# A change to a kernel

A Trainium2 kernel in raw Bass. Each change is traced through the code before it is run; then its result is given, and at the end why.

## The inputs

From the reference program:

~~~python
kernel_name = 'mk_gnn_ffn_d4_gnn_r8_9f68f3'
~~~

The reference program's inputs, by name, type and shape:

~~~text
x: float32 [2500, 256]
src: int32 [80000]
dst: int32 [80000]
L0_gnn_W_l: float32 [256, 256]
L0_gnn_W_r: float32 [256, 256]
L0_gnn_b_r: float32 [256]
L0_ffn_Wr: float32 [256, 8]
L0_ffn_br: float32 [8]
L0_ffn_W1: float32 [8, 256, 512]
L0_ffn_b1: float32 [8, 512]
L0_ffn_W2: float32 [8, 512, 256]
L0_ffn_b2: float32 [8, 256]
L0_ffn_gamma: float32 [256]
L0_ffn_beta: float32 [256]
L1_gnn_W: float32 [256, 256]
L1_gnn_b: float32 [256]
L1_gnn_gamma: float32 [256]
L1_gnn_beta: float32 [256]
L1_ffn_router_w1: float32 [256, 128]
L1_ffn_router_b1: float32 [128]
L1_ffn_router_w2: float32 [128, 6]
L1_ffn_router_b2: float32 [6]
L1_ffn_expert_w1: float32 [6, 256, 256]
L1_ffn_expert_b1: float32 [6, 256]
L1_ffn_expert_w2: float32 [6, 256, 256]
L1_ffn_expert_b2: float32 [6, 256]
L1_ffn_expert_w3: float32 [6, 256, 256]
L1_ffn_expert_b3: float32 [6, 256]
L2_gnn_W1: float32 [256, 1024]
L2_gnn_b1: float32 [1024]
L2_gnn_W2: float32 [1024, 256]
L2_gnn_b2: float32 [256]
L2_ffn_gamma: float32 [256]
L2_ffn_beta: float32 [256]
L2_ffn_Wr: float32 [256, 8]
L2_ffn_br: float32 [8]
L2_ffn_W1: float32 [8, 256, 512]
L2_ffn_b1: float32 [8, 512]
L2_ffn_W2: float32 [8, 512, 256]
L2_ffn_b2: float32 [8, 256]
L3_gnn_W: float32 [256, 64]
L3_gnn_Wl: float32 [4, 64]
L3_gnn_Wr: float32 [4, 64]
L3_gnn_b: float32 [64]
L3_ffn_Wr: float32 [256, 8]
L3_ffn_br: float32 [8]
L3_ffn_W1: float32 [8, 256, 256]
L3_ffn_b1: float32 [8, 256]
L3_ffn_g1: float32 [8, 256]
L3_ffn_be1: float32 [8, 256]
L3_ffn_m1: float32 [8, 256]
L3_ffn_v1: float32 [8, 256]
L3_ffn_W2: float32 [8, 256, 256]
L3_ffn_b2: float32 [8, 256]
L3_ffn_g2: float32 [8, 256]
L3_ffn_be2: float32 [8, 256]
L3_ffn_m2: float32 [8, 256]
L3_ffn_v2: float32 [8, 256]
L3_ffn_Wo: float32 [8, 256, 256]
L3_ffn_bo: float32 [8, 256]
~~~

## The kernel

This version passes the check below. Parts that the changes do not touch are left out, as marked.

~~~python
from contextlib import ExitStack
import concourse.bass as bass
from concourse import mybir
F32 = mybir.dt.float32
F32R = mybir.dt.float32r
F16 = mybir.dt.float16
I32 = mybir.dt.int32
ALU = mybir.AluOpType
ACT = mybir.ActivationFunctionType
AX = mybir.AxisListType
P = 128
N = 2500
D = 256
DK = D // P
NT = -(-N // P)
NP = NT * P
BLK = 512
NB = NP // BLK
TB = BLK // P
# ... lines 20 to 47 left out
class Steps:
    def __init__(self, eng, sem, base=0):
        self.eng, self.sem, self.n = eng, sem, base
    def step(self, ins):
        ins.then_inc(self.sem, 1)
        self.n = self.n + 1
    def join(self, ins):
        self.step(ins)
        self.eng.wait_ge(self.sem, self.n)
# ... lines 57 to 63 left out
    sem = nc.alloc_semaphore
# ... lines 65 to 199 left out
def stats_steps(own, dve, st, mean, var, tmp, twice):
    own.step(dve.tensor_tensor(mean, st[:, :, 1], st[:, :, 4], ALU.add))
    own.step(dve.tensor_tensor(tmp, st[:, :, 1], st[:, :, 4], ALU.subtract))
    own.join(dve.tensor_tensor(var, st[:, :, 2], st[:, :, 5], ALU.add))
    own.step(dve.tensor_scalar(mean, mean, 0.5, None, ALU.mult))
    own.step(dve.tensor_scalar(var, var, 1.0 / D, None if twice else EPS, ALU.mult, *(() if twice else (ALU.add,))))
    own.join(dve.tensor_tensor(tmp, tmp, tmp, ALU.mult))
    own.join(dve.scalar_tensor_tensor(var, tmp, 0.25, var, ALU.mult, ALU.add))
    if twice:
        own.join(dve.tensor_scalar(var, var, 1.0 + EPS, EPS * EPS, ALU.mult, ALU.add))
def prepare(nc, m, mats, all_stored, ahead):
    sem = nc.alloc_semaphore
    dve_own, root, spread, diag, copied, topped, top_turned = (
        sem(f"deg_{s}") for s in ("dve", "root", "spread", "diag", "copied", "topped", "top_turned"))
    loaded, w_turned, w_copied = (sem(f"wturn_{s}") for s in ("loaded", "turned", "copied"))
    x_turned, x_copied, ahead_in = sem("x_turned"), sem("x_copied"), sem("first_block_in")
    consts, flagged, ranked, picked, numbered, indexed, fetched, kept, stored, written = (
        sem(f"spare_{s}") for s in ("consts", "flagged", "ranked", "picked", "numbered", "indexed", "fetched",
                                    "kept", "stored", "rows_written"))
# ... lines 219 to 275 left out
            def turn_x(n):
                b, k = divmod(n, DK)
                if n >= 4:
                    pe.wait_ge(x_copied, n - 3)
                for q in range(TB):
                    mm = pe.transpose(tps[:, n % 4, q * P:(q + 1) * P], m.xn[:, b * TB + q, k * P:(k + 1) * P], m.ident[:, :])
                mm.then_inc(x_turned, 1)
# ... lines 283 to 383 left out
    sem = nc.alloc_semaphore
    built, slot_free = sem("onehots_built"), sem("onehots_used")
    x_own, want_root, root = sem("x_stats"), sem("x_var"), sem("x_root")
    high_out, rest_mm, low_out = sem("high_copied"), sem("high_taken"), sem("low_copied")
    turned, row_out = sem("counts_turned"), sem("counts_copied")
    high_stored, low_stored, row_stored = ([sem(f"{n}_stored{u}") for u in range(2)] for n in ("high", "low", "row"))
# ... lines 390 to 575 left out
def phase_norm(nc, m, name, src, out, outT=None, gamma=None, beta=None, scale=None, finish=None, kept=None, twice=False,
               ahead=None):
    sem = nc.alloc_semaphore
    dve_own, want_root, root, rooted, normed, ready = (
        sem(f"{name}_{s}") for s in ("dve", "want_root", "root", "rooted", "normed", "ready"))
# ... lines 581 to 676 left out
def phase_gather(nc, m, name, y, kind, first, row=None, w=None, w_self=None, bias=None, gamma=None, beta=None, kept=None, ahead=None, bn=None):
    sem = nc.alloc_semaphore
# ... lines 679 to 682 left out
    with (
# ... lines 684 to 698 left out
        nc.psum_tensor(f"{name}_nps", [P, DK, BLK], F32) as nps,
# ... lines 700 to 707 left out
        TURN_AT = 18 if kind == "loop" else 14
        want_root, root, off_made, scaled, ready, turned, turned_out, affine_in, stored = (
            sem(f"{name}_{n}") for n in ("want_root", "root", "off_made", "scaled", "ready", "turned", "turned_out",
                                         "affine_in", "stored"))
# ... lines 712 to 881 left out
            def stats(b, i, src):
                cut = slice(b * TB, (b + 1) * TB)
                for t in range(b * TB, (b + 1) * TB):
                    own.step(dve.bn_stats(st[:, i, t, :], src[:, t, :]))
                dve.wait_ge(own.sem, own.n)
                mean, var, tmp = (stat[:, i, j, cut] for j in range(3))
                stats_steps(own, dve, st[:, i, cut, :], mean, var, tmp, False)
                dve.sem_inc(want_root, 1)
                dve.wait_ge(root, b * ROOTS + i + 1)
                own.join(dve.reciprocal(tmp, var))
                return mean, tmp
            def scale_x(b, i):
                for t in range(b * TB, (b + 1) * TB):
                    dve.tensor_scalar(x_out[:, t, :], m.x[:, t, :], stat[:, i, 0, t:t + 1], stat[:, i, 2, t:t + 1],
                                      ALU.subtract, ALU.mult).then_inc(ready, 1)
# ... lines 897 to 948 left out
def softmax_steps(own, dve, exp, lg, top, tmp, T, EX):
    def wide(a):
        return a.unsqueeze(2).to_broadcast([P, T, EX])
    own.join(dve.tensor_reduce(top, lg, AX.X, ALU.max))
    own.join(dve.tensor_tensor(lg, lg, wide(top), ALU.subtract))
    exp()
    own.join(dve.tensor_reduce(tmp, lg, AX.X, ALU.add))
    own.join(dve.reciprocal(tmp, tmp))
    own.join(dve.tensor_tensor(lg, lg, wide(tmp), ALU.mult))
# ... lines 958 to 983 left out
def weight_views(m, widths):
    flat, at, views = m.xn[:, :, :].rearrange("p t d -> p (t d)"), 0, []
    for w_in, w_out in zip([D] + widths, widths + [D]):
        size = 2 * (w_in // P) * w_out
        views.append(flat[:, at:at + size].rearrange("p (u k n) -> p u k n", u=2, k=w_in // P))
        at += size
    return views
def phase_routed(nc, m, name, kind, EX, wr, br, widths, mats, biases, bout, func, RB, held, wr1=None, br1=None):
    sem = nc.alloc_semaphore
    r = Mem()
    r.EX, r.RB, r.held, r.func, r.mats = EX, RB, held, func, mats
    r.NH = NH = len(widths)
    NL = NH + 1
    r.outs = outs = widths + [D]
# ... lines 998 to 1006 left out
    loaded, dve_own, want_exp, exped, logits, pe_hid, act_hid, consts = (
        sem(f"{name}_{s}") for s in ("loaded", "dve", "want_exp", "exped", "logits", "pe_hid", "act_hid", "consts"))
# ... lines 1009 to 1013 left out
    r.w_in = [[sem(f"{name}_w{i}_in{u}") for u in range(2)] for i in range(NL)]
    KR = 1 if kind == "mlp" else DK
# ... lines 1016 to 1021 left out
    with ExitStack() as ctx:
        sb = lambda n, shape, dt=F32: ctx.enter_context(nc.sbuf_tensor(f"{name}_{n}", shape, dt))
# ... lines 1024 to 1028 left out
        with ExitStack() as wctx:
# ... lines 1030 to 1033 left out
            with ExitStack() as rctx:
                rb = lambda n, shape, dt=F32: rctx.enter_context(nc.sbuf_tensor(f"{name}_{n}", shape, dt))
# ... lines 1036 to 1250 left out
def routed_blocks(nc, m, name, r, pair_w):
    sem = nc.alloc_semaphore
    EX, RT, RB, NBK, NH, FT, KT = r.EX, r.RT, r.RB, r.NBK, r.NH, r.FT, r.KT
    XB, YB = 4, 2
# ... lines 1255 to 1257 left out
    PARTS = ((0, 0), (0, 1), (1, 0))
    x_in, y_put = [sem(f"{name}_x_in{i}") for i in range(XB)], [sem(f"{name}_y_put{i}") for i in range(YB)]
    turned, x_high, x_low, y_mm, y_out = (sem(f"{name}_{s}") for s in ("turned", "x_high", "x_low", "y_mm", "y_out"))
    h_mm, h_act, h_low = ([sem(f"{name}_{s}{i}") for i in range(NH)] for s in ("h_mm", "h_act", "h_low"))
    w_high, w_low = ([sem(f"{name}_{s}{i}") for i in range(NH + 1)] for s in ("w_high", "w_low"))
# ... lines 1263 to 1276 left out
    with ExitStack() as ctx:
        sb = lambda n, shape, dt=F32: ctx.enter_context(nc.sbuf_tensor(f"{name}_{n}", shape, dt))
        x_parts = [sb(f"x_{s}", [P, 2, DK, RB], F32R) for s in ("high", "low")]
        h_parts = [[sb(f"h{i}_{s}", [P, 2, FT[i], RB], F32R) for s in ("high", "low")] for i in range(NH)]
# ... lines 1281 to 1286 left out
        x_rows, y_rows = sb("x_rows", [P, XB, RT, D]), sb("y_rows", [P, YB, RT, D])
# ... lines 1288 to 1290 left out
        y_ps = ctx.enter_context(nc.psum_tensor(f"{name}_yps", [P, 2, BLK // D, D], F32))
        with nc.Block() as block:
# ... lines 1293 to 1313 left out
            def _(pool):
# ... lines 1315 to 1326 left out
                ahead = NH + XB
# ... lines 1328 to 1335 left out
            def _(pe):
# ... lines 1337 to 1350 left out
                def layer(i, b):
                    src, low = (x_parts, x_low) if i == 0 else (h_parts[i - 1], h_low[i - 1])
# ... lines 1353 to 1410 left out
            def _(dve):
# ... lines 1412 to 1433 left out
                own = Steps(dve, own_sem)
                for b in range(HB):
# ... lines 1436 to 1443 left out
                    dve.sem_inc(summed[b], 1)
def phase_experts(nc, m, name, EX, func, widths, mats, biases, dest, picked=False, bn=None, loaded=0, dense=None, row=None):
    sem = nc.alloc_semaphore
# ... lines 1447 to 1449 left out
    NL = NH + 1
    YC, HC = TB + 1, FT[-1] + 1
    w_in = [sem(f"{name}_w_in{u}") for u in range(2)]
# ... lines 1453 to 1456 left out
    x_high, x_low = sem(f"{name}_x_high"), sem(f"{name}_x_low")
    w_high, w_low = ([sem(f"{name}_{s}{u}") for u in range(2)] for s in ("w_high", "w_low"))
    h_low = [sem(f"{name}_h{i}_low") for i in range(NH)]
    if picked:
        RX, wr, br, bout = picked
        r_loaded, r_dve, r_pe, want_exp, exped, mean_in, w_ready, w_turned, mixed, picks_made = (
            sem(f"{name}_{s}") for s in ("r_loaded", "r_dve", "r_pe", "want_exp", "exped", "mean_in", "w_ready", "w_turned",
                                         "mixed", "picks_made"))
    if dense:
        wr, br, bout = dense
# ... lines 1467 to 1472 stand in the diff
        xT_flat = m.xT[:, :, :].rearrange("p k n -> p (k n)")
        w_sb, h_sb, h_at = weight_views(m, widths), [], 0
        o_flat = m.o[:, :, :].rearrange("p t d -> p (t d)")
        h_home = o_flat if dense else xT_flat
# ... lines 1477 to 1481 left out
        x_parts = [sb(f"x_{s}", [P, DK, NP], F32R) for s in ("high", "low")]
        w_parts = [[sb(f"w{i}_{s}", [P, 2, KT[i], outs[i]], F32R) for s in ("high", "low")] for i in range(NL)]
        h_parts = [[sb(f"h{i}_{s}", [P, 2, FT[i], BLK], F32R) for s in ("high", "low")] for i in range(NH)]
        PARTS = ((0, 0), (0, 1), (1, 0))
        if picked:
            r = Mem()
            wr_sb, br_sb = sb("wr", [P, DK, RX]), sb("br", [P, RX])
            lg, wd, mean = sb("lg", [P, 1, RX]), sb("wd", [P, 1, RX]), sb("mean", [P, DK])
            spare = m.xn[:, :, :].rearrange("p t d -> p (t d)")[:, NT * D - 1024:]
            bo_sb, mean_w, w_row = spare[:, 0:D], spare[:, D:2 * D].rearrange("p (k n) -> p k n", k=DK), spare[:, 2 * D:2 * D + P]
            r.m1, r.i1, r.m2, r.i2, r.d, r.w1, r.w2, r.tmp = (
                sb(n, [P, 1])[:, :] for n in ("m1", "i1", "m2", "i2", "d", "rw1", "rw2", "tmp"))
            r.hot1, r.hot2, r.rest = (sb(n, [P, 1, RX])[:, :, :] for n in ("hot1", "hot2", "rest"))
# ... lines 1495 to 1500 stand in the diff
            return min(BLK, N - b * BLK)
        h_ps = [ctx.enter_context(nc.psum_tensor(f"{name}_hps{i}", [P, FT[i], BLK], F32)) for i in range(NH)]
# ... lines 1503 to 1511 stand in the diff
                e = e2 * 2 + u
                if picked:
                    e = eng.value_load(m.picks[0:1, u:u + 1], min_val=0, max_val=RX - 1)
                if not isinstance(e2, int) or e2:
                    eng.wait_ge(y_mm, (e - 1) * (NB * TB) + YC)
                if isinstance(e2, int) and not picked and u < loaded:
                    eng.sem_inc(w_in[u], 16 * NL)
                else:
                    for i in range(NL):
                        eng.dma_start(w_sb[i][:, u, :, :], mats[i](e)).then_inc(w_in[u], 16)
                if bn is None:
                    for i in range(NH):
                        eng.dma_start(b_sb[i][:, u, 0, :], biases[i](e), allow_slow_non_contiguous=True).then_inc(b_in[u], 16)
                else:
                    for i in range(NH):
                        eng.dma_start(b_sb[i][:, u, :, :], bn[i][:, :, ds(e * FT[i], FT[i])]).then_inc(b_in[u], 16)
        first_low = 1
        def low_weights(eng, e2, u, lo, hi=NL):
            eng.wait_ge(w_high[u], e2 * NL + hi)
            for i in range(lo, hi):
                eng.tensor_tensor(w_parts[i][1][:, u, :, :], w_sb[i][:, u, :, :], w_parts[i][0][:, u, :, :].bitcast(F32),
                                  ALU.subtract).then_inc(w_low[u], 1)
        @block.sync
        def _(sp):
            if picked:
                sp.dma_start(wr_sb[:, :, :], rows(wr)).then_inc(r_loaded, 16)
# ... lines 1538 to 1547 stand in the diff
                sp.dma_start(bo_sb[0:EX, :], bout).then_inc(bo_in, 16)
            if pairs > 1:
                with sp.Fori(1, pairs) as e2:
# ... lines 1551 to 1557 stand in the diff
                for b in range(NB):
                    xv = m.x[:, b * TB:(b + 1) * TB, :]
                    pool.tensor_tensor(xv, xv, row_sb[:, :].unsqueeze(1).to_broadcast([P, TB, D]), ALU.add)
            if pairs > 1:
                with pool.Fori(1, pairs) as e2:
                    for u in range(2):
                        low_weights(pool, e2, u, 0)
        @block.tensor
        def _(pe):
            def layer0(e2, v):
# ... lines 1568 to 1574 stand in the diff
                    pe.wait_ge(h_act[0], n * FT[0] + (f + 1))
                    for k in range(DK):
                        for j, (w, x) in enumerate(PARTS):
                            mm = pe.matmul(h_ps[0][:, f, 0:width(b)], w_parts[0][w][:, u, k, f * P:(f + 1) * P],
                                           x_parts[x][:, k, b * BLK:b * BLK + width(b)],
                                           start=(k == 0 and j == 0), stop=(k == DK - 1 and j == 2))
                    mm.then_inc(h_mm[0], 1)
# ... lines 1582 to 1587 stand in the diff
                    for k in range(FT[0]):
                        for j, (w, h) in enumerate(PARTS):
                            mm = pe.matmul(h_ps[1][:, f, 0:width(b)], w_parts[1][w][:, u, k, f * P:(f + 1) * P],
                                           h_parts[0][h][:, v % 2, k, 0:width(b)],
                                           start=(k == 0 and j == 0), stop=(k == FT[0] - 1 and j == 2))
                    mm.then_inc(h_mm[1], 1)
# ... lines 1594 to 1607 stand in the diff
                        for j, (h, w) in enumerate(PARTS):
                            mm = pe.matmul(y_ps[0:tokens, q, 0:D], h_parts[-1][h][:, v % 2, k, q * P:q * P + tokens],
# ... lines 1610 to 1624 stand in the diff
                mm.then_inc(wt_made, 1)
            def mix_biases(v):
                lo, hi = mixed_tiles(v)
                pe.wait_ge(w_turned, (hi - 1) // TB + 1)
                pe.wait_ge(bo_in, 16)
                for i in range(hi - lo):
                    mm = pe.matmul(y_ps[:, i, D:2 * D], wT[:, lo + i, :], bo_sb[0:EX, :], start=True, stop=True)
                mm.then_inc(mixed, 1)
            def pair(e2, more, routing=False):
                for v in range(per_pair):
                    if NH == 2:
# ... lines 1636 to 1641 stand in the diff
                        mix_biases(v)
                    if v + 1 < per_pair:
# ... lines 1644 to 1651 stand in the diff
                pe.wait_ge(r_loaded, 48)
                pe.wait_ge(mean_in, 1)
                for k in range(DK):
                    mm = pe.matmul(logits, mean_w[:, k, :], wr_sb[:, k, :], start=(k == 0), stop=(k == DK - 1))
                mm.then_inc(r_pe, 1)
                pe.wait_ge(w_ready, 1)
                pe.transpose(y_ps[0:RX, 1, D:D + P], wd[:, 0, :], m.ident[:, :]).then_inc(r_pe, 1)
                pe.wait_ge(w_turned, 1)
                pe.matmul(mix, w_row[0:RX, :], bo_sb[0:RX, :], start=True, stop=True).then_inc(mixed, 1)
# ... lines 1661 to 1666 stand in the diff
                    pair(0, True, True)
                with pe.Fori(1 if dense else 0, pairs - 1) as e2:
# ... lines 1669 to 1671 left out
        def _(act):
            for i in range(NH):
                act.sem_inc(h_act[i], FT[i])
            def hidden(i, e2, v):
# ... lines 1676 to 1683 left out
                for f in range(FT[i]):
                    act.wait_ge(h_mm[i], n * FT[i] + (f + 1 + (HC if i else 0)))
                    bias = b_sb[i][:, u, 0, f:f + 1]
                    scale = 1.0 if bn is None else b_sb[i][:, u, 1, f:f + 1]
                    act.wait_ge(h_low[i], n * FT[i] + (f + 1))
                    w = width(b)
                    act.activation(h_sb[i][:, f, 0:w], h_ps[i][:, f, 0:w], func, bias=bias, scale=scale)
                    act.activation(h_parts[i][0][:, v % 2, f, 0:w], h_ps[i][:, f, 0:w], func, bias=bias,
                                   scale=scale).then_inc(h_act[i], 1)
            def high_weights(e2, u):
                act.wait_ge(w_in[u], (e2 + 1) * (16 * NL))
                for i in range(NL):
# ... lines 1696 to 1701 stand in the diff
                act.activation(wT[:, b * TB:(b + 1) * TB, :].rearrange("p (a i) n -> p a (i n)", a=2),
                               y_ps[0:EX, 2:4, D:2 * D], ACT.Copy).then_inc(w_turned, 1)
            def pair(e2, more, routing=False):
# ... lines 1705 to 1719 stand in the diff
                        high_weights(e2 + 1, 0)
            if picked:
                act.activation(x_parts[0][:, 1, 0:N], m.xT[:, 1, 0:N], ACT.Copy, accum_out=mean[:, 1:2]).then_inc(x_high, 1)
                act.activation(x_parts[0][:, 0, 0:N], m.xT[:, 0, 0:N], ACT.Copy).then_inc(x_high, 1)
                for i, ap in enumerate((lg[:, :, :], lg[:, :, :], r.d)):
                    act.wait_ge(want_exp, i + 1)
# ... lines 1726 to 1740 stand in the diff
                with act.Fori(1 if dense else 0, pairs - 1) as e2:
                    pair(e2, True)
            pair(pairs - 1, False)
        @block.vector
        def _(dve):
            if not picked:
                dve.sem_inc(y_add, TB)
            for i in range(NH):
                dve.sem_inc(h_low[i], FT[i])
            own = Steps(dve, sem(f"{name}_dve"))
            if picked:
                r_own = Steps(dve, r_dve)
                asked = [0]
                def exp():
                    dve.sem_inc(want_exp, 1)
                    asked[0] += 1
                    dve.wait_ge(exped, asked[0])
                L, no = lg[:, :, :], m.expert_no[:, 0:1, 0:RX]
                r_own.join(dve.tensor_reduce(mean[:, 0:1], m.xT[:, 0, 0:N], AX.X, ALU.add))
                dve.wait_ge(x_high, 1)
                r_own.join(dve.tensor_scalar(mean[:, :], mean[:, :], 1.0 / N, None, ALU.mult))
                dve.tensor_copy(mean_w[:, :, :], mean[:, :].unsqueeze(2).to_broadcast([P, DK, P])).then_inc(mean_in, 1)
                dve.wait_ge(r_loaded, 48)
# ... lines 1764 to 1775 left out
                dve.sem_inc(picks_made, 1)
                top2_weights(r_own, dve, exp, r)
                r_own.step(dve.tensor_tensor(r.hot1, r.hot1, r.w1.unsqueeze(2).to_broadcast([P, 1, RX]), ALU.mult))
                r_own.step(dve.tensor_copy(m.pair_w[:, 0:1], r.w1))
                r_own.step(dve.tensor_copy(m.pair_w[:, 1:2], r.w2))
                r_own.join(dve.tensor_tensor(r.hot2, r.hot2, r.w2.unsqueeze(2).to_broadcast([P, 1, RX]), ALU.mult))
                dve.tensor_tensor(wd[:, :, :], r.hot1, r.hot2, ALU.add).then_inc(w_ready, 1)
                dve.wait_ge(x_high, 2)
            def x_rest(b):
# ... lines 1785 to 1811 stand in the diff
                d = dest[:, lo:hi, :]
                dve.tensor_tensor(d, y_ps[:, 0:hi - lo, D:2 * D], d, ALU.add).then_inc(added, 1)
                dve.wait_ge(added, v - MIX_AT[0] + 1)
            if picked:
                low_weights(dve, 0, 0, 0, first_low)
# ... lines 1817 to 1820 left out
                dve.sem_inc(y_add, TB)
            def low(i, e2, v):
                n = e2 * per_pair + v
                for f in range(FT[i]):
                    dve.wait_ge(h_act[i], (n + 1) * FT[i] + (f + 1))
                    w = width(v % NB)
                    dve.tensor_tensor(h_parts[i][1][:, v % 2, f, 0:w], h_sb[i][:, f, 0:w],
                                      h_parts[i][0][:, v % 2, f, 0:w].bitcast(F32), ALU.subtract).then_inc(h_low[i], 1)
            def pair(e2, more, routing=False):
                for v in range(per_pair):
                    u, b = v // NB, v % NB
                    n = e2 * per_pair + v
                    if routing and v in MIX_AT:
# ... lines 1834 to 1845 stand in the diff
                        tokens = min(P, width(b) - q * P)
                        if picked:
                            w = m.pair_w[0:tokens, u:u + 1]
                        elif dense:
                            w = m.wd[0:tokens, t, ds(e2 * 2 + u, 1)]
                        else:
                            w = m.ones[0:tokens, 0:1]
# ... lines 1853 to 1864 stand in the diff
    IT = H // GRP * NB
    QN = NT // 4
    RING, ARING, PARTS = 13, 4, 4
    first = N - (NT - 1) * P
    CAP = EXP_TOP - 3.0
    sem = nc.alloc_semaphore
    w_in, xl_mm, xl_out, el_mm, el_out, el_kept, xl_done, own_sem, consts = (
        sem(f"att_{n}") for n in ("w_in", "xl_mm", "xl_out", "el_mm", "el_out", "el_kept", "xl_done", "dve", "consts"))
    peaks, peaks_turned, peak_diag, peak_mm, picked, placed, spare_mm, ask, told = (
        sem(f"att_{n}") for n in ("peaks", "peaks_turned", "peak_diag", "peak_mm", "picked", "placed", "spare_mm", "ask",
                                  "told"))
    weighted, high_done, low_done = sem("att_weighted"), sem("att_high"), sem("att_low")
    masked, used, plain_a, used_plain, evicted, acc_read, fin_done, exp_done, tail = (
        sem(f"att_{n}") for n in ("masked", "mask_used", "plain_a", "plain_used", "evicted", "acc_read", "fin",
# ... lines 1879 to 1884 stand in the diff
            return ctx.enter_context(nc.sbuf_tensor(f"att_{n}", shape, dt))
        w_sb = sb("w", [P, DK, DO])
# ... lines 1887 to 1894 left out
        S = sb("masked", [P, RING, BLK], F32R)
        o, fin, neg = sb("o", [P, TB, GRP, DA]), sb("fin", [P, TB, GRP, DO]), sb("neg", [P, TB, GRP, DO])
        rs = sb("rs", [P, 2, TB, GRP])
        ps = ctx.enter_context(nc.psum_tensor("att_ps", [P, 8, BLK], F32))
# ... lines 1899 to 1906 left out
        at = NT * (2 * DA + H + DA)
# ... lines 1908 to 1920 left out
        with nc.Block() as block:
# ... lines 1922 to 1997 left out
            def _(dve):
# ... lines 1999 to 2024 left out
                top = ps[:, 1, 0:H]
# ... lines 2026 to 2042 left out
                def low(i):
# ... lines 2044 to 2053 left out
        with nc.Block() as block:
# ... lines 2055 to 2066 left out
            def _(dve):
# ... lines 2068 to 2079 left out
                def finish(it):
                    g, c = it // NB, it % NB
                    v = sums[:, it % 2, :, :, :]
                    pos = v[:, :, 1:GRP + 1, :]
                    every = v[:, :, 0, :].rearrange("p q (h w) -> p q h w", h=GRP)
                    sf = s_f[:, c * TB:(c + 1) * TB, g * GRP:(g + 1) * GRP]
                    ov = o[:, :, :, :]
                    dve.wait_ge(evicted, it * (GRP + 1) + GRP + 1)
                    own.join(dve.tensor_tensor(ov, pos[:, :, :, 0:DA], pos[:, :, :, DA:2 * DA], ALU.add))
                    yield
                    own.join(dve.tensor_tensor(ov, ov, pos[:, :, :, 2 * DA:3 * DA], ALU.subtract))
                    yield
                    own.join(dve.tensor_tensor(ov, ov, pos[:, :, :, 3 * DA:4 * DA], ALU.subtract))
                    yield
                    own.join(dve.tensor_tensor(ov, ov, every[:, :, :, 0:DA], ALU.add))
                    yield
                    own.join(dve.tensor_tensor(ov, ov, every[:, :, :, DA:2 * DA], ALU.add))
                    dve.sem_inc(acc_read, 1)
                    yield
                    own.join(dve.tensor_tensor(rs[:, 0, :, :], o[:, :, :, DO], sf, ALU.mult))
                    yield
                    own.join(dve.tensor_scalar(rs[:, 0, :, :], rs[:, 0, :, :], 1e-12, None, ALU.max))
                    yield
                    own.join(dve.reciprocal(rs[:, 1, :, :], rs[:, 0, :, :]))
                    yield
                    dve.tensor_tensor(rs[:, 1, :, :], rs[:, 1, :, :], sf, ALU.mult).then_inc(rs_made, 1)
                    yield
                    yield
                    dve.wait_ge(fin_scaled, (it + 1) * TB * GRP)
                    flat = fin[:, :, :, :].rearrange("p q h d -> p (q h) d")
                    dve.tensor_tensor(flat, flat, bias[:, :].unsqueeze(1).to_broadcast([P, TB * GRP, DO]),
                                      ALU.add).then_inc(fin_done, 1)
                    yield
                    xv = m.x[:, c * TB:(c + 1) * TB, g * GRP * DO:(g + 1) * GRP * DO]
                    by_row = lambda w: w[:, :, :, :].rearrange("p q h d -> p q (h d)")
                    dve.wait_ge(exp_done, it + 1)
                    own.join(dve.scalar_tensor_tensor(xv, by_row(neg), 1.0, xv, ALU.min, ALU.add))
                    yield
                    own.join(dve.scalar_tensor_tensor(xv, by_row(fin), 0.0, xv, ALU.max, ALU.add))
                for it in range(IT):
                    steps = finish(it - 1) if it else iter(())
                    for u in range(1, GRP + 1):
                        for t in range(NT):
                            mask(it, u, t)
                            if (u - 1) * NT + t >= 8 and t % 2:
# ... lines 2125 to 2132 stand in the diff
                    n = it * (GRP + 1) + u
                    if u == 0:
# ... lines 2135 to 2137 left out
                    else:
                        act.wait_ge(used, it * GRP * NT + u * NT)
                    banks = ps[:, n % 2 * TB:(n % 2 + 1) * TB, :]
                    if u == 0:
                        act.activation(sums[:, it % 2, :, u, :], banks[:, :, 0:PW], ACT.Copy).then_inc(evicted, 1)
                        return
                    h = it // NB * GRP + u - 1
                    for q in range(TB):
                        t = it % NB * TB + q
                        act.activation(sums[:, it % 2, q, u, 0:2 * DA], banks[:, q, 0:2 * DA], ACT.Copy,
                                       scale=s_g[:, t, h:h + 1])
                    act.activation(sums[:, it % 2, :, u, 2 * DA:PW], banks[:, :, 2 * DA:PW], ACT.Copy).then_inc(evicted, 1)
                def exps(it):
                    act.wait_ge(rs_made, it + 1)
                    for q in range(TB):
                        for u in range(GRP):
                            act.activation(fin[:, q, u, :], o[:, q, u, 0:DO], ACT.Copy,
                                           scale=rs[:, 1, q, u:u + 1]).then_inc(fin_scaled, 1)
                    act.wait_ge(fin_done, it + 1)
                    act.activation(neg[:, :, :, :], fin[:, :, :, :], ACT.Exp).then_inc(exp_done, 1)
                for it in range(IT):
                    for t in range(NT):
# ... lines 2160 to 2163 left out
                        act.activation(plain[:, n % ARING, :], A[:, t, :], ACT.Copy).then_inc(plain_a, 1)
# ... lines 2165 to 2168 left out
                        exps(it - 1)
                    for u in range(1, GRP):
# ... lines 2171 to 2176 stand in the diff
                    n = it * (GRP + 1) + u
                    if n >= 2 and t == 0:
# ... lines 2179 to 2203 left out
def phase_store(nc, m, out):
    stored = nc.alloc_semaphore("stored")
# ... lines 2206 to 2212 left out
def program(nc, i, out, upto=99):
# ... lines 2214 to 2217 left out
    with ExitStack() as ctx:
        def sb(name, shape, dt=F32):
            return ctx.enter_context(nc.sbuf_tensor(name, shape, dt))
        m.x = sb("x_tok", [P, NT, D])
        m.xT = sb("x_feat", [P, DK, NP])
        m.ident, m.ones = sb("ident", [P, P]), sb("ones", [P, P])
# ... lines 2224 to 2229 left out
        m.deg_part = sb("deg_part", [P, NT, NT // 4])
        m.has_low = sb("has_low", [1, 1], I32)
        m.deg, m.inv_count, m.dinv_loop, m.dinv = (sb(n, [P, NT]) for n in ("deg", "inv_count", "dinv_loop", "dinv"))
# ... lines 2233 to 2238 stand in the diff
        def token_tiles(name):
            tiles = ctx.enter_context(ExitStack())
            m.xn, m.o = (tiles.enter_context(nc.sbuf_tensor(f"{name}_tok", [P, NT, D], F32)) for name in (f"{name}xn", f"{name}o"))
            return tiles
        turned = ctx.enter_context(ExitStack())
        m.wl, m.wr, m.wg = (turned.enter_context(nc.sbuf_tensor(n, [P, DK, D], F32)) for n in ("wl_t", "wr_t", "wg_t"))
# ... lines 2245 to 2268 left out
        mats3 = expert_mats(i["L3_ffn_W1"], i["L3_ffn_W2"], i["L3_ffn_Wo"])
# ... lines 2270 to 2273 left out
        phases = [
# ... lines 2275 to 2277 left out
            lambda: phase_experts(nc, m, "e0", 2, ACT.Gelu, [FH], expert_mats(i["L0_ffn_W1"], i["L0_ffn_W2"]),
                                  expert_bias(i["L0_ffn_b1"]), m.o,
                                  picked=(8, i["L0_ffn_Wr"], i["L0_ffn_br"], i["L0_ffn_b2"]), row=i["L0_ffn_beta"]),
# ... lines 2281 to 2289 left out
            lambda: phase_gather(nc, m, "g2", m.xn, "keep", first, i["L2_gnn_b2"],
                                 ahead=lambda: [(v[:, u, :, :], w(u)) for v, w in zip(weight_views(m, [FH]), mats2) for u in range(2)],
                                 bn=(vectors, constants)),
            lambda: phase_experts(nc, m, "e2", 2, ACT.Gelu, [FH],
                                  mats2, [lambda e: per_partition(i["L2_gnn_b1"][e * FH:(e + 1) * FH])], m.x, loaded=2),
            lambda: phase_norm(nc, m, "n8", m.x, m.o, m.xT, gamma=i["L2_ffn_gamma"], beta=i["L2_ffn_beta"], kept=m.xn_rows,
                               twice=True),
            lambda: without_tiles("e3", phase_routed, "e3", "top", 8, i["L2_ffn_Wr"], i["L2_ffn_br"], [FH],
# ... lines 2298 to 2307 stand in the diff
            if phase is drop_turned:
                phase()
# ... lines 2310 to 2313 left out
def kernel(**inputs):
# ... lines 2315 to 2320 left out
    for name, value in inputs.items():
        a = _np.ascontiguousarray(value)
        arrays[f"in_{name}"] = a
        views[name] = nc.dram_tensor(f"in_{name}", a.shape, _mybir.dt.from_np(a.dtype), kind="ExternalInput").ap()
# ... lines 2325 to 2328 left out
~~~

## The check

Each version is built for the chip and then run in the instruction-level simulator with its race detector on. The run must end, and the outputs must be finite and agree with the reference within bounds. A version can fail by a data race, a semaphore race, a deadlock, NaN or inf, wrong values, a read of memory that it has not written, or a refusal by the build. The simulator fills memory that was never written with NaN and refuses most reads of bytes that still belong to an earlier tile. The race detector takes semaphore waits and drains, with what follows from them, as order. Queue order serves between TensorE's matmuls and transposes, except in the row-tile case below; on another engine it does not order a compute instruction's write after an earlier compute instruction's read, whatever the distance. It also counts as data races, when nothing orders them, two engines on one PSUM bank and 32-partition quadrant, reads included; two matmuls from different row tiles of one tiling mode into one bank and quadrant; and two Pool instructions in which different Q7 cores both read or both write the same 16 partitions, the cores being counted from each operand's start partition. A wait on an engine's compute instruction covers its earlier compute instructions. Most reads of SBUF or PSUM bytes last written under another tensor's name are refused, padding included.

## Change 1, to the kernel above

~~~diff
--- before.py
+++ after.py
@@ -1467,6 +1467,9 @@
         r_loaded, r_dve, logits_made, want_exp, exped, w_ready, wt_made, w_turned, mixed, added, bo_in, logits_read = (
             sem(f"{name}_{s}") for s in ("r_loaded", "r_dve", "logits", "want_exp", "exped", "w_ready", "wt_made", "w_turned",
                                          "mixed", "added", "bo_in", "logits_read"))
+        x_scaled, x_turned, x_dve, wr_high, wr_low = (
+            sem(f"{name}_{s}") for s in ("x_scaled", "x_turned", "x_dve", "wr_high", "wr_low"))
+        want_root, root = sem(f"{name}_want_root"), sem(f"{name}_root")
     with ExitStack() as ctx:
         sb = lambda n, shape, dt=F32: ctx.enter_context(nc.sbuf_tensor(f"{name}_{n}", shape, dt))
         outs = widths + [D]
@@ -1495,6 +1498,10 @@
         if dense:
             wr_sb, br_sb, bo_sb = sb("wr", [P, DK, EX]), sb("br", [P, EX]), sb("bo", [P, D])
             lg, top, tmp = sb("lg", [P, NT, EX]), sb("top", [P, NT]), sb("tmp", [P, NT])
+            wr_parts = [sb(f"wr_{s}", [P, DK, EX], F32R) for s in ("high", "low")]
+            used = sum(2 * (w_in // P) * w_out for w_in, w_out in zip([D] + widths, outs))
+            x_rows = m.xn[:, :, :].rearrange("p t d -> p (t d)")[:, used:used + 2 * TB * D].rearrange("p (b q d) -> p b q d", b=2, q=TB)
+            ROUTED = ((0, 2 * TB, TB - 1), (2 * TB, NT, 1))
             wT = o_flat[0:EX, NP:2 * NP].rearrange("p (t n) -> p t n", t=NT)
         row_sb, row_in = sb("row", [P, D]) if row is not None else None, sem(f"{name}_row_in")
         def width(b):
@@ -1503,9 +1510,14 @@
         y_ps = ctx.enter_context(nc.psum_tensor(f"{name}_yps", [P, TB, BLK], F32))
         block = ctx.enter_context(nc.Block())
         per_pair = 2 * NB
-        TURN_AT, MIX_AT = range(1, NB + 1), range(2, 9)
+        TURN_AT, MIX_AT = range(1, NB + 1), range(3, per_pair)
         def mixed_tiles(v):
-            return (2 * (v - 2), 2 * (v - 1)) if v <= NB else (8 + 4 * (v - 6), 12 + 4 * (v - 6))
+            return (2 * (v - 3), 2 * (v - 2)) if v <= NB else (6 + 4 * (v - 6), min(NT, 10 + 4 * (v - 6)))
+        def turned_x(b):
+            at = D if b == 1 else 0
+            return y_ps[:, :, at:at + D].rearrange("p q (k n) -> p q k n", k=DK)
+        def x_part(i, b):
+            return x_parts[i][:, :, b * BLK:(b + 1) * BLK].rearrange("p k (q n) -> p q k n", q=TB)
         pairs = EX // 2
         def load_pair(eng, e2):
             for u in range(2):
@@ -1538,10 +1550,10 @@
                 sp.dma_start(br_sb[:, :], br.partition_broadcast(P)).then_inc(r_loaded, 16)
                 sp.dma_start(bo_sb[0:RX, :], bout).then_inc(r_loaded, 16)
                 sp.wait_ge(picks_made, 1)
+            load_pair(sp, 0)
             if dense:
                 sp.dma_start(wr_sb[:, :, :], rows(wr)).then_inc(r_loaded, 16)
                 sp.dma_start(br_sb[:, :], br.partition_broadcast(P)).then_inc(r_loaded, 16)
-            load_pair(sp, 0)
             if row is not None:
                 sp.dma_start(row_sb[:, :], row.partition_broadcast(P)).then_inc(row_in, 16)
             if dense:
@@ -1551,7 +1563,8 @@
                     load_pair(sp, e2)
         @block.gpsimd
         def _(pool):
-            low_weights(pool, 0, 0, first_low)
+            if not dense:
+                low_weights(pool, 0, 0, first_low)
             low_weights(pool, 0, 1, 0)
             if row is not None:
                 pool.wait_ge(row_in, 16)
@@ -1568,7 +1581,7 @@
                 u, b = v // NB, v % NB
                 n = e2 * per_pair + v
                 if b == 0:
-                    pe.wait_ge(w_low[u], (e2 + 1) * NL)
+                    pe.wait_ge(w_low[u], e2 * NL + (1 if dense else NL))
                 if u == 0:
                     pe.wait_ge(x_low, b + 1)
                 for f in range(FT[0]):
@@ -1582,6 +1595,8 @@
             def layer1(e2, v):
                 u, b = v // NB, v % NB
                 n = e2 * per_pair + v
+                if dense and b == 0:
+                    pe.wait_ge(w_low[u], e2 * NL + 2)
                 pe.wait_ge(h_low[0], (n + 2) * FT[0])
                 for f in range(FT[1]):
                     pe.wait_ge(h_act[1], n * FT[1] + (f + 1))
@@ -1594,14 +1609,18 @@
             def last(e2, v, routing=False):
                 u, b = v // NB, v % NB
                 n = e2 * per_pair + v
+                if dense and b == 0:
+                    pe.wait_ge(w_low[u], e2 * NL + NL)
                 pe.wait_ge(h_low[-1], (n + 2) * FT[-1])
+                if routing and v + 2 < NB:
+                    pe.wait_ge(x_low, v + 3)
                 for q in range(TB):
                     if routing and v in MIX_AT and q == 0:
                         pe.wait_ge(added, v - MIX_AT[0] + 1)
                     if routing and v in TURN_AT and q == 2:
                         pe.wait_ge(w_turned, v)
-                    if routing and v == 0 and q == TB - 1:
-                        pe.wait_ge(logits_read, 1)
+                    if routing and v in (0, 2) and q == ROUTED[v // 2][2]:
+                        pe.wait_ge(logits_read, v // 2 + 1)
                     tokens = min(P, width(b) - q * P)
                     pe.wait_ge(y_add, n * TB + (q + 1))
                     for k in range(FT[-1]):
@@ -1610,15 +1629,26 @@
                                            w_parts[-1][w][:, u, k, :],
                                            start=(k == 0 and j == 0), stop=(k == FT[-1] - 1 and j == 2))
                     mm.then_inc(y_mm, 1)
-            def logits():
-                pe.wait_ge(r_loaded, 32)
-                for t in range(NT):
+            def logits(i):
+                lo, hi, q = ROUTED[i]
+                pe.wait_ge(wr_low, 1)
+                pe.wait_ge(x_low, -(-hi // TB))
+                for t in range(lo, hi):
                     for k in range(DK):
-                        mm = pe.matmul(y_ps[:, TB - 1, D + t * EX:D + (t + 1) * EX], m.xT[:, k, t * P:(t + 1) * P],
-                                       wr_sb[:, k, :], start=(k == 0), stop=(k == DK - 1))
+                        for j, (w, x) in enumerate(PARTS):
+                            mm = pe.matmul(y_ps[:, q, D + (t - lo) * EX:D + (t - lo + 1) * EX],
+                                           x_parts[x][:, k, t * P:(t + 1) * P], wr_parts[w][:, k, :],
+                                           start=(k == 0 and j == 0), stop=(k == DK - 1 and j == 2))
                 mm.then_inc(logits_made, 1)
+            def turn_x(b):
+                pe.wait_ge(x_scaled, b + 1)
+                out = turned_x(b)
+                for q in range(TB):
+                    for k in range(DK):
+                        mm = pe.transpose(out[:, q, k, :], x_rows[:, b % 2, q, k * P:(k + 1) * P], m.ident[:, :])
+                mm.then_inc(x_turned, 1)
             def turn_weights(b):
-                pe.wait_ge(w_ready, 1)
+                pe.wait_ge(w_ready, 1 if b < 2 else 2)
                 for q in range(TB):
                     mm = pe.transpose(y_ps[0:EX, 2 + q // 2, D + q % 2 * P:D + (q % 2 + 1) * P], m.wd[:, b * TB + q, 0:EX],
                                       m.ident[:, :])
@@ -1636,6 +1666,8 @@
                         layer1(e2, v)
                     if routing and v:
                         pe.wait_ge(y_add, v * TB + TB)
+                    if routing and v + 2 < NB:
+                        turn_x(v + 2)
                     if routing and v in TURN_AT:
                         turn_weights(v - 1)
                     if routing and v in MIX_AT:
@@ -1644,8 +1676,8 @@
                         layer0(e2, v + 1)
                     elif more:
                         layer0(e2 + 1, 0)
-                    if routing and v == 0:
-                        logits()
+                    if routing and v in (0, 2):
+                        logits(v // 2)
                     last(e2, v, routing)
             if picked:
                 logits, mix = y_ps[:, 0, D:D + RX], y_ps[:, 2, D:2 * D]
@@ -1661,6 +1693,9 @@
             pe.sem_inc(y_mm, YC)
             if NH == 2:
                 pe.sem_inc(h_mm[1], HC)
+            if dense:
+                turn_x(0)
+                turn_x(1)
             layer0(0, 0)
             if pairs > 1:
                 if dense:
@@ -1696,6 +1731,10 @@
                     act.activation(w_parts[i][0][:, u, :, :], w_sb[i][:, u, :, :], ACT.Copy).then_inc(w_high[u], 1)
             def high_x(b):
                 cut = slice(b * BLK, (b + 1) * BLK)
+                if dense:
+                    act.wait_ge(x_turned, b + 1)
+                    act.activation(x_part(0, b), turned_x(b), ACT.Copy).then_inc(x_high, 1)
+                    return
                 act.activation(x_parts[0][:, :, cut], m.xT[:, :, cut], ACT.Copy).then_inc(x_high, 1)
             def turned_weights(b):
                 act.wait_ge(wt_made, b + 1)
@@ -1705,15 +1744,18 @@
                 for v in range(per_pair):
                     if NH == 2:
                         hidden(1, e2, v)
+                    if routing and v + 2 < NB:
+                        high_x(v + 2)
                     if routing and v in TURN_AT:
                         turned_weights(v - 1)
                     if v + 1 < per_pair:
                         hidden(0, e2, v + 1)
                     elif more:
                         hidden(0, e2 + 1, 0)
-                    if routing and v == 0:
-                        act.wait_ge(want_exp, 1)
-                        act.activation(lg[:, :, :], lg[:, :, :], ACT.Exp).then_inc(exped, 1)
+                    if routing and v in (0, 2):
+                        lo, hi, _q = ROUTED[v // 2]
+                        act.wait_ge(want_exp, v // 2 + 1)
+                        act.activation(lg[:, lo:hi, :], lg[:, lo:hi, :], ACT.Exp).then_inc(exped, 1)
                     if v == 1:
                         high_weights(e2, 1)
                     elif v == NB + 1 and more:
@@ -1726,15 +1768,23 @@
                     act.activation(ap, ap, ACT.Exp).then_inc(exped, 1)
                 act.wait_ge(r_pe, 2)
                 act.activation(w_row[0:RX, :], y_ps[0:RX, 1, D:D + P], ACT.Copy).then_inc(w_turned, 1)
-            if not picked:
+            if dense:
+                high_x(0)
+                high_x(1)
+            elif not picked:
                 high_x(0)
             high_weights(0, 0)
-            if not picked:
+            if dense:
+                act.wait_ge(r_loaded, 32)
+                act.activation(wr_parts[0][:, :, :], wr_sb[:, :, :], ACT.Copy).then_inc(wr_high, 1)
+            elif not picked:
                 for b in range(1, NB):
                     high_x(b)
             if not dense:
                 act.wait_ge(x_low, NB)
             hidden(0, 0, 0)
+            if dense:
+                tail_root(act, m, want_root, root, NT - TB, NT)
             if pairs > 1:
                 if dense:
                     pair(0, True, True)
@@ -1785,27 +1835,57 @@
                 cut = slice(b * BLK, b * BLK + (width(b) if picked else BLK))
                 if not picked:
                     dve.wait_ge(x_high, b + 1)
+                if dense:
+                    dve.tensor_tensor(x_part(1, b), turned_x(b), x_part(0, b).bitcast(F32), ALU.subtract).then_inc(x_low, 1)
+                    return
                 dve.tensor_tensor(x_parts[1][:, :, cut], m.xT[:, :, cut], x_parts[0][:, :, cut].bitcast(F32),
                                   ALU.subtract).then_inc(x_low, 1)
-            if not picked:
+            def scale_x(b):
+                if b >= 2:
+                    dve.wait_ge(x_turned, b - 1)
+                for q in range(TB):
+                    t = b * TB + q
+                    ins = dve.tensor_scalar(x_rows[:, b % 2, q, :], m.x[:, t, :], m.tail_stat[:, 0, t:t + 1],
+                                            m.tail_stat[:, 3, t:t + 1], ALU.subtract, ALU.mult)
+                ins.then_inc(x_scaled, 1)
+            def last_stats():
+                x_own = Steps(dve, x_dve)
+                for t in range(NT - TB, NT):
+                    x_own.step(dve.bn_stats(m.tail_st[:, t, :], m.x[:, t, :]))
+                dve.wait_ge(x_dve, x_own.n)
+                tail_norm(x_own, dve, m, want_root, root, NT - TB, NT)
+            if dense:
+                scale_x(0)
+                scale_x(1)
                 x_rest(0)
-                low_weights(dve, 0, 0, 0, first_low)
-            for b in range(0 if picked else 1, NB):
-                x_rest(b)
-            def route():
-                L = lg[:, :, :]
-                r_own = Steps(dve, r_dve)
+                x_rest(1)
+                for i in range(NL):
+                    low_weights(dve, 0, 0, i, i + 1)
+                scale_x(2)
+                dve.wait_ge(wr_high, 1)
+                dve.tensor_tensor(wr_parts[1][:, :, :], wr_sb[:, :, :], wr_parts[0][:, :, :].bitcast(F32),
+                                  ALU.subtract).then_inc(wr_low, 1)
+            else:
+                if not picked:
+                    x_rest(0)
+                    low_weights(dve, 0, 0, 0, first_low)
+                for b in range(0 if picked else 1, NB):
+                    x_rest(b)
+            r_own = Steps(dve, r_dve) if dense else None
+            def route(i):
+                lo, hi, q = ROUTED[i]
+                L, T = lg[:, lo:hi, :], hi - lo
                 def exp():
                     dve.sem_inc(want_exp, 1)
-                    dve.wait_ge(exped, 1)
+                    dve.wait_ge(exped, i + 1)
                 dve.wait_ge(r_loaded, 32)
-                dve.wait_ge(logits_made, 1)
-                dve.tensor_tensor(L, y_ps[:, TB - 1, D:D + NT * EX].rearrange("p (t e) -> p t e", e=EX),
-                                  br_sb[:, :].unsqueeze(1).to_broadcast([P, NT, EX]), ALU.add).then_inc(logits_read, 1)
-                dve.wait_ge(logits_read, 1)
-                softmax_steps(r_own, dve, exp, L, top[:, :], tmp[:, :], NT, EX)
-                dve.tensor_copy(m.wd[:, :, :], L).then_inc(w_ready, 1)
-                dve.wait_ge(w_ready, 1)
+                dve.wait_ge(logits_made, i + 1)
+                dve.tensor_tensor(L, y_ps[:, q, D:D + T * EX].rearrange("p (t e) -> p t e", e=EX),
+                                  br_sb[:, :].unsqueeze(1).to_broadcast([P, T, EX]), ALU.add).then_inc(logits_read, 1)
+                dve.wait_ge(logits_read, i + 1)
+                softmax_steps(r_own, dve, exp, L, top[:, lo:hi], tmp[:, lo:hi], T, EX)
+                dve.tensor_copy(m.wd[:, lo:hi, :], L).then_inc(w_ready, 1)
+                dve.wait_ge(w_ready, i + 1)
             def add_biases(v):
                 lo, hi = mixed_tiles(v)
                 dve.wait_ge(mixed, v - MIX_AT[0] + 1)
@@ -1834,12 +1914,16 @@
                         add_biases(v)
                     if NH == 2:
                         low(1, e2, v)
+                    if routing and v + 2 < NB:
+                        x_rest(v + 2)
+                        if v + 3 < NB:
+                            scale_x(v + 3)
                     if v + 1 < per_pair:
                         low(0, e2, v + 1)
                     elif more:
                         low(0, e2 + 1, 0)
-                    if routing and v == 0:
-                        route()
+                    if routing and v in (0, 2):
+                        route(v // 2)
                     for q in range(TB):
                         t = b * TB + q
                         dve.wait_ge(y_mm, n * TB + (q + 1 + YC))
@@ -1853,12 +1937,24 @@
                         dve.scalar_tensor_tensor(dest[0:tokens, t, :], y_ps[0:tokens, q, 0:D], w, dest[0:tokens, t, :], ALU.mult,
                                                  ALU.add).then_inc(y_add, 1)
             low(0, 0, 0)
+            if dense:
+                last_stats()
             if pairs > 1:
                 if dense:
                     pair(0, True, True)
                 with dve.Fori(1 if dense else 0, pairs - 1) as e2:
                     pair(e2, True)
             pair(pairs - 1, False)
+def tail_norm(own, dve, m, want_root, root, lo, hi):
+    mean, var, tmp, scale = (m.tail_stat[:, i, lo:hi] for i in range(4))
+    stats_steps(own, dve, m.tail_st[:, lo:hi, :], mean, var, tmp, False)
+    dve.sem_inc(want_root, 1)
+    dve.wait_ge(root, 1)
+    own.join(dve.reciprocal(scale, var))
+def tail_root(act, m, want_root, root, lo, hi):
+    var = m.tail_stat[:, 1, lo:hi]
+    act.wait_ge(want_root, 1)
+    act.activation(var, var, ACT.Sqrt).then_inc(root, 1)
 def phase_attention(nc, m, W, Wl, Wr, b):
     H = HEADS
     GRP = 2
@@ -1879,6 +1975,7 @@
                                   "exp", "tail"))
     a_in = [sem(f"att_a_in{i}") for i in range(4)]
     rs_made, fin_scaled = sem("att_rs_made"), sem("att_fin_scaled")
+    want_root, root = sem("att_want_root"), sem("att_root")
     el_in = [sem(f"att_el_in{i}") for i in range(2)]
     with ExitStack() as ctx:
         def sb(n, shape, dt=F32):
@@ -2125,8 +2222,17 @@
                                 next(steps, None)
                     for _s in steps:
                         pass
-                for _s in finish(IT - 1):
-                    pass
+                def stats(lo, hi):
+                    for t in range(lo, hi):
+                        own.step(dve.bn_stats(m.tail_st[:, t, :], m.x[:, t, :]))
+                EARLY = (NB - 1) * TB
+                stats(0, 9)
+                for i, _s in enumerate(finish(IT - 1)):
+                    if i == 9:
+                        stats(9, EARLY)
+                    if i == 11:
+                        dve.wait_ge(own.sem, own.n)
+                        tail_norm(own, dve, m, want_root, root, 0, EARLY)
             @block.scalar
             def _(act):
                 def evict(it, u):
@@ -2171,6 +2277,7 @@
                         evict(it, u)
                 evict(IT - 1, GRP)
                 exps(IT - 1)
+                tail_root(act, m, want_root, root, 0, (NB - 1) * TB)
             @block.tensor
             def _(pe):
                 def product(it, u, t):
@@ -2233,6 +2340,7 @@
         m.dinv_row = sb("dinv_row", [P, NP])
         m.edge_col = m.dinv_row[:, 0:2 * NCOLP].bitcast(F16).rearrange("p (i c d) -> p i c d", i=2, d=2)
         m.wd = sb("route_w", [P, NT, 8])
+        m.tail_st, m.tail_stat = m.wd[:, :, 0:6], m.deg_part[:, :, 0:4].rearrange("p t j -> p j t")
         m.pair_w = sb("pair_w", [P, 2])
         m.spare_col = sb("spare_col", [P, NT])
         m.picks = sb("picks", [1, 2], I32)
@@ -2298,10 +2406,9 @@
                                   [i["L2_ffn_W1"], i["L2_ffn_W2"]], [i["L2_ffn_b1"]], i["L2_ffn_b2"], ACT.Gelu, BLK // 2, True),
             lambda: phase_norm(nc, m, "n9", m.x, m.xn, m.xT),
             lambda: without_tiles("a3", phase_attention, i["L3_gnn_W"], i["L3_gnn_Wl"], i["L3_gnn_Wr"], i["L3_gnn_b"]),
-            lambda: phase_norm(nc, m, "n10", m.x, m.o, m.xT, ahead=[(v[:, 0, :, :], w(0)) for v, w in zip(weight_views(m, [256, 256]), mats3)]),
             lambda: phase_experts(nc, m, "e4", 8, ACT.Relu, [256, 256],
                                   mats3,
-                                  [i["L3_ffn_b1"], i["L3_ffn_b2"]], m.x, loaded=1, dense=(i["L3_ffn_Wr"], i["L3_ffn_br"], i["L3_ffn_bo"]),
+                                  [i["L3_ffn_b1"], i["L3_ffn_b2"]], m.x, dense=(i["L3_ffn_Wr"], i["L3_ffn_br"], i["L3_ffn_bo"]),
                                   bn=constants),
         ]
         for phase in phases[:upto]:
~~~

### Trace

1. The hunks, in order.
- Phase setup adds semaphores `x_scaled`, `x_turned`, `x_dve`, `wr_high`, `wr_low`, `want_root`, `root`.
- SBUF setup adds `wr_parts`, the view `x_rows` in the tail of `m.xn`, and `ROUTED`.
- Block setup moves `MIX_AT` to 3..9, changes `mixed_tiles`, and adds `turned_x` (four banks of `y_ps`) and `x_part`.
- SP loads weights before the router. Pool drops dense weight 0 of u=0.
- PE gets finer `w_low` waits, `logits(i)` in two parts, and `turn_x(b)`.
- ACT `high_x` reads `turned_x(b)`. The exp is split, the router high part is made, and `tail_root` is called.
- DVE gets `scale_x`, `last_stats`, `route(i)`, and `x_rest` from PSUM.
- Helpers `tail_norm` and `tail_root` are new. Attention computes statistics for tiles 0..15.
- `m.tail_st` aliases `m.wd`, and `m.tail_stat` aliases `m.deg_part`. Phase n10 and its preload go away.

2. Constants: NT=20, NB=5, TB=4, DK=2, per_pair=10, FT=[2,2], NL=3, EX=8. `y_ps` is [P,4,512] fp32, four banks. Each `h_ps` takes two, so all eight banks are in use.

3. Does `x_rows` overlap the weights? `used` = 3·2·2·256 = 3072, and the view takes 2·4·256 = 2048, ending at 5120 = NT·D. It fits exactly. `h_home` lies in `m.o`, and `wT` in the second half of `o_flat`, so neither meets it. Closed.

4. Statistics. The last `finish` in attention touches only c=4, tiles 16..19. `stats(0, 9)` and `stats(9, 16)` read tiles 0..15, whose last writes were joined in the previous `finish` calls. `tail_norm` waits on `root`, and ACT supplies it after `exps(IT - 1)`. Tiles 16..19 get theirs in `last_stats`, before `scale_x(4)` at v=1. `route(0)` writes `m.wd[:, 0:8]` at v=0, and `last_stats` uses tiles 16..19. `route(1)` comes at v=2, after the statistics of the tail were joined. `scale_x(b)` reads `m.x` tiles before the pair adds into them: at v=0 tiles 0..3 are written, while tiles 16..19 remain to be scaled. Closed.

5. Can the start deadlock? DVE `scale_x(0)`, `scale_x(1)` wait for nothing. PE `turn_x(0)`, `turn_x(1)` wait `x_scaled` 1 and 2. ACT `high_x(0)`, `high_x(1)` wait `x_turned` 1 and 2. DVE `x_rest` waits `x_high`. `high_weights(0, 0)` waits `w_in[0]` 48, and SP now loads all three matrices, because `loaded` is 0. DVE makes three low parts of u=0, which Pool no longer makes. PE `layer0(0, 0)` needs `w_low[0]` ≥ 1. No cycle.

6. PSUM at the start. `turned_x(b)` is `y_ps[:, :, at:at + D]` with `at = D if b == 1 else 0`. So b=0 uses columns 0..255 of all four banks and b=1 uses columns 256..511 of the same four banks. The bytes are disjoint, but the banks and quadrants are not. Is there order between PE writing b=1 and ACT reading b=0?
- PE: `turn_x(0)` ends with `mm.then_inc(x_turned, 1)`, then `turn_x(1)` waits only `pe.wait_ge(x_scaled, b + 1)`, value 2.
- DVE raises `x_scaled` to 2 in `scale_x(1)`. That precedes `x_rest(0)` and has no wait, since `if b >= 2:` skips it.
- ACT: `act.wait_ge(x_turned, b + 1)` with value 1, then `activation(x_part(0, 0), turned_x(0), ...)` over all four banks.
No wait of PE depends on `x_high` or `x_low` before `turn_x(1)`, and no wait of ACT's first read needs `x_turned` 2. The write and the read are unordered on banks 0..3, all quadrants. The Trainium skill's PSUM page says such pairs raise a collision at disjoint columns too. This is a data race under the stated rule.

7. The readers make a second pair. DVE `x_rest(0)` waits `x_high` ≥ 1 and reads `turned_x(0)`. ACT `high_x(1)` waits `x_turned` ≥ 2 and reads `turned_x(1)` in the same banks. Nothing links them, and reads against reads count. DVE `x_rest(0)` is also free against PE `turn_x(1)`.

8. Does `turn_x(2)`, at v=0, collide with the earlier reads? It waits `x_scaled` 3, raised by `scale_x(2)`, issued after `x_rest(1)`. A wait on a DVE compute instruction covers the earlier ones, and `x_rest(1)` waited `x_high` 2, which covers ACT. Closed, so the missing order is specific to blocks 0 and 1.

9. v=0 after `turn_x(2)`. PE issues `layer0(0, 1)` with `x_low` ≥ 2, then `logits(0)`. That has `ROUTED[0] = (0, 8, 3)` and waits `wr_low` 1 and `x_low` ≥ 2. It writes bank 3, columns 256 onward. ACT `high_x(2)` and DVE `x_rest(2)` read all four banks, columns 0..255. The wait for `x_low` 3 stands only in `last`, which is later. The waits of `layer0(0, 1)` are for `h_act[0]` 3 and 4, supplied by `hidden(0, 0, 0)`, issued before `high_x(2)`. So bank 3 is a second data race. At v=2, `logits(1)` waits `x_low` 5, which covers `x_rest(4)`. That one closes.

10. Bias mixing. v=3,4,5 give tiles (0,2), (2,4), (4,6), in banks 0 and 1 while ACT reads banks 2 and 3. v=6..9 give (6,10), (10,14), (14,18), (18,20), after `last` at v=5 waited `w_turned` 5. All 20 tiles are covered once. `turn_weights(2)` waits `w_ready` 2, produced by `route(1)` at v=2, and runs at v=3. Closed.

11. Other PSUM order. `last(0, 0)` waits `x_low` 3 before overwriting columns 0..255, and `turn_x(3)` at v=1 follows `y_add` 8, so the accumulations are read out first. `logits_read` guards bank 3 at v=0 and bank 1 at v=2. Closed.

12. Weighing. Values, waits and space trace through. The start-up pair of step 6 is unordered on every schedule that a detector of semaphore order would examine, and it is met before any matmul. Steps 7 and 9 add further unordered pairs. The forecast is a PSUM bank data race between PE `turn_x(1)` and the reads of `turned_x(0)`.

Verdict before the run: it fails with a data race (chance of passing: 5 in 100).

### Result

The version failed with a data race.

~~~text
PsumBankConflict: PSUM bank conflict (core 0): Activation READ(e4_yps) and the earlier PE WRITE(e4_yps) both use PSUM bank 4, partitions 0-31, and nothing orders them: the earlier instruction is PE instruction #10285 and engine Activation is only synchronized with PE instructions through #10283.
Prior Instruction I-31281 :  PE Matmult out=[dt.float32@e4_yps_set+384:[[2048, 128], [1, 128]]] in=[dt.float32@ident_set:[[128, 128], [1, 128]], dt.float32@a3xn_tok_set+4224:[[5120, 128], [1, 128]]] start_tensor_calc=True stop_tensor_calc=True is_transpose=True tile_size=(128, 128) tile_position=(0, 0) 
Current Instruction I-33519 : ACT Activation wait:S[e4_x_turned]>=1 out=[dt.float32r@e4_x_high_set:[[5120, 128], [128, 4], [2560, 2], [1, 128]]] in=[dt.float32@e4_yps_set:[[2048, 128], [512, 4], [1, 256]], 0, 1, 0] func=ActivationFunctionType.Copy  update:S[e4_x_high]++1
~~~

## Trying a fix

Step 6: #10283 ends `turn_x(0)`; `x_turned` 1 releases Activation I-33519, the `e4_yps` read. #10285, I-31281, is `turn_x(1)`. `turn_x` must await `x_low` b+1; this also cures steps 7 and 9 and `turn_weights(v - 1)`, whose bank 2 and 3 writes race with `turned_x(v + 2)` reads.

~~~diff
--- before.py
+++ after.py
@@ -1648,4 +1648,5 @@
                         mm = pe.transpose(out[:, q, k, :], x_rows[:, b % 2, q, k * P:(k + 1) * P], m.ident[:, :])
                 mm.then_inc(x_turned, 1)
+                pe.wait_ge(x_low, b + 1)
             def turn_weights(b):
                 pe.wait_ge(w_ready, 1 if b < 2 else 2)
~~~

`x_rest(b)` waits for `high_x(b)`, so `x_low` b+1 covers both readers before PE writes `y_ps` again. The new risk is a cycle, but both readers stand ahead of anything that needs PE's next work: at v=0 to 2 they need only `layer1(0, v)`, already issued. Counts and space stay as they are. What remains is a fault hidden later, in the normalisation moved into the phase or its values. Chance of passing: 80 in 100.

The patched version passed the check.

The passing run, in the simulator and not on a chip, confirms the cure: `turn_x(b)` now ends after both readers. It tests neither the `logits(0)` nor the `turn_weights` pairs alone. The wait also orders more than the fault asks: `layer0(0, 1)` writes `h_ps` and is now held for `x_low` 3, where it needs only 2. It adds nothing for `layer0(0, 0)`, whose wait for `w_low[0]` 1 already follows `x_rest(1)` on DVE. The forecast's "need only `layer1(0, v)`" is not exact: the readers also stand behind waits on earlier PE work, `layer0(0, 0)` at v=0 and `last(0, v - 1)` too at v=1 and v=2, all already issued.

## Why change 1 failed

The deciding rule is in the check and in the Trainium skill's PSUM page: two engines on one bank and quadrant need order, even at different columns. Before the change `high_x` and `x_rest` read `m.xT` in SBUF, so no `x` block passed through `y_ps`. A chip would be harmed when the accesses overlap: the page measured `PSUM_COLLISION` and wrong reads for a TensorE write beside a ScalarE read at disjoint columns.

The trace in hindsight. Step 6 decided it, naming the exact pair; the message confirms it. Steps 1 and 5 misstate the Pool hunk: `low_weights(pool, 0, 0, first_low)` with `first_low = 1` made the low parts of weights 1 and 2 of u=0, while DVE already made that of weight 0, so Pool drops two parts and not weight 0. This does not touch the verdict.

Steps 7 and 9 name further pairs (DVE `x_rest(0)` beside ACT `high_x(1)`; `logits(0)` in bank 3 beside `high_x(2)`). They hold in the code and the message does not name them. In the patched version the wait at the end of `turn_x` orders them.

Step 8 closes `turn_x(2)` rightly, but its words that the missing order is specific to blocks 0 and 1 are too wide, as step 9 shows. Step 11 closes the rest of the PSUM order wrongly: at v=1 `turn_weights(0)` writes banks 2 and 3 after waiting for `w_ready` 1, while ACT's `high_x(3)` may still read all four banks, and at v=2 `turn_weights(1)`, which also waits only for `w_ready` 1, stands the same way to `high_x(4)`. In the patched version PE has by then waited for `x_low` 4 and 5. The passing run supports the closings of steps 3, 4 and 5, in the simulator.

To carry over. When a change stages several blocks through one PSUM tensor, list the banks and quadrants of each view, not its columns. For each pair of engines sharing a bank and quadrant, find the wait that orders their accesses there, of the next block or of anything else, reads against reads included.
